# A change to a kernel

A Trainium2 kernel in Tile. Each change is traced through the code before it is run; then its result is given, and at the end why.

## The inputs

From the reference program:

~~~python
kernel_name = 'mk_adaln_d2_jaxref_r8_197e6f'
~~~

The reference program's inputs, by name, type and shape:

~~~text
L0_attn_x: float32 [16, 256, 128]
L0_attn_Wqkv: float32 [128, 384]
L0_attn_bqkv: float32 [384]
L0_attn_Wout: float32 [128, 128]
L0_attn_bout: float32 [128]
L0_attn_rel_emb: float32 [511, 8]
L0_ffn_router_w: float32 [128, 16]
L0_ffn_router_b: float32 [16]
L0_ffn_gate_up_proj: float32 [16, 128, 256]
L0_ffn_gate_up_bias: float32 [16, 256]
L0_ffn_down_proj: float32 [16, 128, 128]
L0_ffn_down_bias: float32 [16, 128]
L0_c: float32 [16, 128]
L0_wmod: float32 [128, 768]
L1_attn_Wk: float32 [128, 1024]
L1_attn_Wv: float32 [128, 1024]
L1_attn_Wo: float32 [1024, 128]
L1_attn_gate: float32 [16, 2]
L1_attn_freqs: float32 [16, 64]
L1_ffn_W_r: float32 [128, 128]
L1_ffn_W_k: float32 [128, 128]
L1_ffn_W_v: float32 [128, 128]
L1_ffn_mu_r: float32 [128]
L1_ffn_mu_k: float32 [128]
L1_c: float32 [16, 128]
L1_wmod: float32 [128, 768]
~~~

## The kernel

This version passes the check below. Parts that the changes do not touch are left out, as marked.

~~~python
import math
import struct
from contextlib import ExitStack
import concourse.bass as bass
import concourse.tile as tile
from concourse import mybir
from concourse.bass import ts
from concourse.masks import make_identity
from concourse._compat import with_exitstack
F32 = mybir.dt.float32
AF = mybir.ActivationFunctionType
ALU = mybir.AluOpType
# ... lines 13 to 15 left out
P = 128
B, T, D = 16, 256, 128
NIT = T // P
NCH = B // 2
EPS = 1e-5
NH, DH = 16, 8
NU, NS = 2, 2
NR = NU * NS
ONES = 16
QSCALE = 1.0 / math.sqrt(DH)
ROUTED = (2, 7)
NE, TOPK = 16, 4
ALPHA, LIMIT = 1.702, 7.0
# ... lines 29 to 34 stand in the diff
TWO_PI_IN = 6.283185
PI_IN = 3.1415925
TWO_PI_HI = 6.28125
TWO_PI_LO = TWO_PI - TWO_PI_HI
@with_exitstack
def tile_adaln_two_layers(ctx: ExitStack, tc: tile.TileContext, a: dict, out: bass.AP):
    nc = tc.nc
    const = ctx.enter_context(tc.tile_pool(name="const", bufs=1))
    small = ctx.enter_context(tc.tile_pool(name="small", bufs=4))
    later_loads = []
    def load(name, shape, src, later=False):
        t = const.tile(shape, F32, tag=name, name=name)
        if later:
            later_loads.append(lambda: nc.sync.dma_start(t, src))
# ... lines 49 to 51 left out
    ident = const.tile([P, P], F32, tag="ident", name="ident")
# ... lines 53 to 58 left out
    half_pi = const.tile([P, 1], F32, tag="half_pi", name="half_pi")
# ... lines 60 to 96 left out
    for b in range(4, B, 2):
        later_loads.append(lambda b=b: (load_x(b), load_x(b + 1)))
    freqs = load("freqs", [P, NJ], a["freqs"], later=True)
    gates = const.tile([P, NJ, 2], F32, tag="gates", name="gates")
    by_parity = a["gate"].rearrange("(j two) c -> two j c", two=2)
    for i in range(2):
        later_loads.append(
            lambda i=i: nc.sync.dma_start(gates[i * 64 : (i + 1) * 64], by_parity[i].partition_broadcast(64))
        )
    wr_now = load("wr_now", [P, D], a["WrT"], later=True)
    wk_now = load("wk_now", [P, D], a["WkT"], later=True)
# ... lines 108 to 110 left out
    def gated(dst, src, pool, tag):
        shape = list(dst.shape)
        sign = pool.tile(shape, F32, tag=f"{tag}_sign", name=f"{tag}_sign")
        nc.vector.tensor_scalar(sign, src, 0.0, 2.0, ALU.is_ge, ALU.mult)
        size = pool.tile(shape, F32, tag=f"{tag}_size", name=f"{tag}_size")
# ... lines 116 to 121 stand in the diff
        half = pool.tile([P, B], F32, tag=f"silu_half{n}", name=f"silu_half{n}")
        nc.vector.tensor_scalar(half, c, 0.5, None, ALU.mult)
        sc = pool.tile([P, B], F32, tag=f"silu{n}", name=f"silu{n}")
        nc.scalar.activation(sc, c, AF.Tanh, scale=0.5)
        nc.vector.scalar_tensor_tensor(sc, sc, 1.0, half, ALU.add, ALU.mult)
        return sc
    def modulation(n, wmod, sc, ks, psum):
        pm = psum.tile([P, len(ks), B], F32, tag="m", name=f"pmod{n}_{ks[0]}")
        for i, k in enumerate(ks):
            nc.tensor.matmul(pm[:, i, :], wmod[:, ts(k, D)], sc, start=True, stop=True)
        nc.vector.tensor_copy(mod[n][:, ks[0] : ks[-1] + 1, :], pm)
        for k in (1, 4):
            if k in ks:
                nc.vector.tensor_scalar(mod[n][:, k, :], mod[n][:, k, :], 1.0, None, ALU.add)
    def figures(c, tag):
        stats = small.tile([P, 4, nc.vector.BN_STATS_DIM], F32, tag="stats", name=f"stats_{tag}_{c}")
        mv = small.tile([P, 4, nc.vector.BN_AGGR_DIM], F32, tag="mv", name=f"mv_{tag}_{c}")
# ... lines 139 to 142 left out
    def normalizer(c, mv, pool, tag):
# ... lines 144 to 146 left out
        off = pool.tile([P, 4], F32, tag=f"mean_{tag}", name=f"mean_{tag}_{c}")
# ... lines 148 to 150 left out
    def normed(c, scale_off, pool, tag, place="hn3"):
        rstd, off = scale_off
        hn = pool.tile([P, 4, D], F32, tag=place, name=f"hn_{tag}_{c}")
        for i in range(4):
            nc.scalar.activation(
# ... lines 156 to 158 left out
                bias=off[:, i : i + 1],
                scale=rstd[:, i : i + 1],
            )
        return hn
    def turned(c, hn, psum, tag):
        pt = psum.tile([P, 4, P], F32, tag="m", name=f"pln_{tag}_{c}")
        for i in range(4):
            nc.tensor.transpose(pt[:, i, :], hn[:, i, :], ident)
        return pt
    def modulated(c, pt, shift, scale, dsts):
        for k in range(2):
            b = 2 * c + k
            nc.scalar.activation(
                dsts[k],
                pt[:, 2 * k : 2 * k + 2, :].rearrange("p i t -> p (i t)"),
                AF.Identity,
                bias=mod[1][:, shift, b : b + 1],
                scale=mod[1][:, scale, b : b + 1],
# ... lines 177 to 183 stand in the diff
            for i in range(parts):
                later_loads.append(lambda i=i: nc.sync.dma_start(t[:, ts(i, n), :], src[:, ts(i, n), :]))
            return t
        w_gu = load_moe("w_gu", [P, NE, 2 * D], a["gate_up"].rearrange("e h f -> h e f"), 8)
        b_gu = load_moe("b_gu", [P, 2, NE], a["gate_up_b"], 1)
        w_dn = load_moe("w_dn", [P, NE, D], a["down"].rearrange("e i h -> i e h"), 4)
        logits = moe_in.tile([P, 4 * NCH, NE], F32, tag="logits", name="logits")
        scores_of = moe_in.tile([P, 4 * NCH, NE], F32, tag="scores", name="scores")
        score = [scores_of[:, 4 * c : 4 * c + 4, :] for c in range(NCH)]
        logit = [logits[:, 4 * c : 4 * c + 4, :] for c in range(NCH)]
        def route(c, rt):
            m = 4 * (c - ROUTED[ROUTED.index(c) - 1] if c != ROUTED[0] else c + 1)
            lg = logits[:, 4 * c + 4 - m : 4 * c + 4, :]
            shape = [P, m, NE]
            def tl(nm):
                return rt.tile([P, m, NE], F32, tag=f"rt_{nm}", name=f"rt_{nm}_{c}", bufs=2 if nm == "left" else None)
            def tl1(nm, k=0):
                return rt.tile([P, m], F32, tag=f"rt_{nm}", name=f"rt_{nm}_{c}_{k}")
            def wide(t):
                return t.unsqueeze(2).to_broadcast(shape)
            left, top = lg, None
            for k in range(TOPK):
# ... lines 206 to 209 left out
                at = tl("at")
                nc.vector.tensor_tensor(at, left, wide(most), ALU.is_equal)
                nc.vector.tensor_tensor(at, at, ramp.unsqueeze(1).to_broadcast(shape), ALU.mult)
                yield "late"
                first = tl1("first", k)
                nc.vector.tensor_reduce(first, at, AX.X, ALU.max)
                nc.vector.tensor_tensor(at, at, wide(first), ALU.is_equal)
                yield "late"
                rest = tl("left")
                nc.vector.scalar_tensor_tensor(rest, at, GONE, left, ALU.mult, ALU.add)
                left = rest
            yield "late"
# ... lines 222 to 224 left out
            nc.vector.tensor_tensor(e, lg, wide(top), ALU.subtract)
            nc.scalar.activation(e, e, AF.Exp)
            nc.vector.tensor_tensor(e, e, chosen, ALU.mult)
            yield "late"
            total = tl1("total")
            nc.vector.tensor_reduce(total, e, AX.X, ALU.add)
            nc.vector.reciprocal(total, total)
            nc.vector.tensor_tensor(scores_of[:, 4 * c + 4 - m : 4 * c + 4, :], e, wide(total), ALU.mult)
# ... lines 233 to 239 stand in the diff
            for i in range(4):
                nc.tensor.transpose(psc[:, i, :], score[c][:, i, :], ident)
            scTs[c] = cross.tile([NE, 2 * T], F32, tag="scT", name=f"scT_{c}")
            nc.scalar.activation(scTs[c], psc.rearrange("e i t -> e (i t)"), AF.Copy, scale=1.0 / ALPHA)
            rows_[c] = dram.tile([NE, 2 * T], F32, tag="rows", name=f"scores_{c}")
            nc.sync.dma_start(rows_[c], scTs[c])
        def widened(q):
            c, h = divmod(q, NE // SOME)
            wide[q] = wide_pool.tile([P, SOME, 2 * T], F32, tag="wide", name=f"wide_{q}")
            nc.sync.dma_start(wide[q], rows_[c][h * SOME : (h + 1) * SOME, :].partition_broadcast(P))
        with ExitStack() as scope:
            ap = scope.enter_context(tc.tile_pool(name="attn", bufs=2))
            ap1 = scope.enter_context(tc.tile_pool(name="attn1", bufs=1))
            rt = scope.enter_context(tc.tile_pool(name="route", bufs=2))
            p_m = scope.enter_context(tc.tile_pool(name="pa_m", bufs=8, space=bass.MemoryType.PSUM))
            scope.enter_context(tc.manual_schedule(engines=IN_ORDER | {ENG.SP}))
            home = {"psum": p_m}
            def bank(shape, nm):
                return home["psum"].tile(shape, F32, tag="m", name=nm)
            v_aug = [ap1.tile([P, 4, NH, 32], F32, tag=f"v_aug{i}", name=f"v_aug{i}") for i in range(2)]
            maxima = [ap1.tile([P, NIT, 32], F32, tag=f"maxima{i}", name=f"maxima{i}") for i in range(3)]
            SOON = B - 4
# ... lines 262 to 278 left out
            def rest_of_setup():
# ... lines 280 to 291 left out
                bias = ap1.tile([P, D], F32, tag="bias", name="bias")
# ... lines 293 to 298 left out
                for q in range(4):
                    yield "late"
                    gates, biases = ga[SOON if q == 3 else 0]
# ... lines 302 to 328 left out
            def with_maxima(n, mx):
                b, r = rounds[n]
                c, k = divmod(b, 2)
                turned = ap.tile([P, NIT, 32], F32, tag="turned", name=f"turned_{n}", bufs=3)
                nc.vector.transpose(turned.rearrange("p i t -> p (i t)"), mx.rearrange("p i t -> p (i t)"))
                row = qs[c][r].rearrange("(g x) k t -> x g k t", x=32)[ONES, :, k, :]
                row = row.rearrange("g (i m t) -> m g i t", i=NIT, m=4)
# ... lines 336 to 355 left out
            def values(n, e):
# ... lines 357 to 360 left out
                at = 256 * u + 16 * s
# ... lines 362 to 384 left out
                hn = cross.tile([P, 4, D], F32, tag="hn4", name=f"hn_{tag}_{c}")
# ... lines 386 to 403 left out
            def scaled(c, hn, shift, scale, dst, tag):
                pt = bank([P, 4, P], f"pln_{tag}_{c}")
                for i in range(4):
                    nc.tensor.transpose(pt[:, i, :], hn[:, i, :], ident)
                for k in range(2):
                    b = 2 * c + k
                    nc.scalar.activation(
# ... lines 411 to 413 left out
                        bias=mod[0][:, shift, b : b + 1],
                        scale=mod[0][:, scale, b : b + 1],
# ... lines 416 to 419 left out
            def projected(c, hT, of):
                n = of.stop - of.start
                h2 = hT[:, of, :].rearrange("p k t -> p (k t)")
                at = f"{c}_{of.start}"
                for u in range(NU):
# ... lines 425 to 435 left out
                    pk = bank([P, n, T], f"pk_{at}_{u}")
# ... lines 437 to 448 left out
                pv = bank([P, 2 * n, D], f"pv_{at}")
# ... lines 450 to 460 left out
            def project_first(k, hT):
# ... lines 462 to 467 left out
                rstd, off = (small.tile([P, NIT], F32, tag=f"{nm}_1", name=f"{nm}_a0_{k}") for nm in ("rstd", "off"))
# ... lines 469 to 472 left out
                hn = cross.tile([P, NIT, D], F32, tag="hn4", name=f"hn_a0_{k}")
# ... lines 474 to 480 left out
                pt = bank([P, NIT, P], f"pln_a0_{k}")
                for i in range(NIT):
                    nc.tensor.transpose(pt[:, i, :], hn[:, i, :], ident)
                nc.scalar.activation(
# ... lines 485 to 487 left out
                    bias=mod[0][:, 0, k : k + 1],
                    scale=mod[0][:, 1, k : k + 1],
                )
                yield from projected(0, hT, slice(k, k + 1))
            def attn_end(b):
                o = outs.pop(b)
                yield "end"
                pt = bank([P, NIT, NU, P], f"pot_{b}")
# ... lines 496 to 502 left out
                on = cross.tile([P, NIT, NH, DH], F32, tag="heads", name=f"heads_{b}")
# ... lines 504 to 514 left out
                py = bank([P, NIT, D], f"py_{b}")
# ... lines 516 to 544 left out
            tasks = []
# ... lines 546 to 573 left out
            for n in range(len(rounds) + LAG + 1):
# ... lines 575 to 587 left out
                if n > LAG:
                    values(n - LAG - 1, es.pop(n - LAG - 1))
                take_step("mid")
                take_step("end")
                take_step("take", True)
# ... lines 593 to 600 stand in the diff
                take_step("after", True)
                take_step("late")
                if n == 1:
                    filled(1, nc.gpsimd)
                    later_constants()
# ... lines 606 to 612 stand in the diff
            nc.sync.dma_start(t, src)
# ... lines 614 to 619 stand in the diff
            mp3 = scope.enter_context(tc.tile_pool(name="moe3", bufs=3))
# ... lines 621 to 629 stand in the diff
                c, e = divmod(n, NE)
                h2 = hT2[c].rearrange("p k t -> p (k t)")
                pg = p_g.tile([P, N], F32, tag="g", name=f"pg_{n}")
                nc.tensor.matmul(pg, w_gu[:, e, 0 : 2 * D : 2], h2, start=True, stop=True)
                pu = p_u.tile([P, N], F32, tag="u", name=f"pup_{n}")
                nc.tensor.matmul(pu, w_gu[:, e, 1 : 2 * D : 2], h2, start=True, stop=True)
                g = mp3.tile([P, N], F32, tag="g", name=f"g_{n}")
                nc.vector.tensor_scalar(g, pg, b_gu[:, 0, e : e + 1], LIMIT, ALU.add, ALU.min)
                u = mp3.tile([P, N], F32, tag="u", name=f"u_{n}", bufs=4)
                nc.scalar.activation(u, pu, AF.Identity, bias=b_gu[:, 1, e : e + 1])
                nc.scalar.activation(pg, g, AF.Silu, scale=ALPHA)
                nc.gpsimd.tensor_scalar(u, u, LIMIT, -LIMIT, ALU.min, ALU.max)
                work[n] = pg, u
            def act(n):
                c, e = divmod(n, NE)
                pg, u = work.pop(n)
                nc.vector.scalar_tensor_tensor(u, u, 1.0, pg, ALU.add, ALU.mult)
                nc.gpsimd.tensor_tensor(u, u, wide[n // SOME][:, n % SOME, :], ALU.mult)
# ... lines 648 to 662 left out
            def into_stream(c, o):
                pt = p_m.tile([P, 2, NIT, D], F32, tag="m", name=f"pmo_{c}")
                for k in range(2):
                    for i in range(NIT):
                        nc.tensor.transpose(pt[:, k, i, :], o[:, k, ts(i, P)], ident)
                for k in range(2):
                    b = 2 * c + k
                    nc.vector.tensor_tensor(x[b], pt[:, k], x[b], ALU.add)
            times = late.tile([P, T], F32, tag="v_first1", name="times")
            nc.gpsimd.iota(times, [[1, T]], base=0, channel_multiplier=0, allow_small_or_imprecise_dtypes=True)
            def prepare():
                cT1 = mp.tile([P, B], F32, tag="cT1", name="cT1", bufs=1)
                nc.sync.dma_start(cT1, a["c1T"])
                wmod1 = late.tile([P, 6 * D], F32, tag="phasor1", name="wmod1")
# ... lines 677 to 680 left out
                yield
                modulation(1, wmod1, sc1, tuple(range(6)), p_m)
                yield
                gated(gaT1, mod[1][:, 2, :], behind, "ga1")
                yield
# ... lines 686 to 692 stand in the diff
                    yield
                    turns = mp.tile([P, 2, T], F32, tag="turns", name=f"turns{p}", bufs=1)
                    nc.scalar.activation(turns, theta, AF.Copy, bias=ROUND, scale=1.0 / TWO_PI)
                    yield
                    nc.scalar.activation(turns, turns, AF.Copy, bias=-ROUND)
                    yield
                    for part in (TWO_PI_HI, TWO_PI_LO):
                        nc.vector.scalar_tensor_tensor(theta, turns, -part, theta, ALU.mult, ALU.add)
# ... lines 701 to 713 stand in the diff
                    nc.scalar.activation(t, w, AF.Copy, scale=rest)
# ... lines 715 to 729 stand in the diff
            def first_steps():
                flat = hTs[0].rearrange("p k t -> p (k t)")
                for n in range(2):
                    another(late)
                    yield
                    yield from past_others()
                    pv = p_m.tile([P, 2, T], F32, tag="m", name=f"pv1_{n}")
                    nc.tensor.matmul(pv, w_v1[:, ts(n, P)], flat, start=True, stop=True)
                    v = late.tile([P, 2, T], F32, tag=f"v_first{n}", name=f"v_{n}")
                    nc.scalar.copy(v, pv)
                    firsts[n] = {"v": v}
                    yield
                    yield from past_others()
                    pk = p_m.tile([P, 2, T], F32, tag="m", name=f"pk1_{n}")
                    nc.tensor.matmul(pk, w_k1[:, ts(n, P)], flat, start=True, stop=True)
                    whole = mp.tile([P, 2, T], F32, tag="turns", name=f"whole_{n}", bufs=1)
                    nc.scalar.activation(whole, pk, AF.Copy, bias=ROUND)
                    off = whole
                    nc.vector.scalar_tensor_tensor(off, whole, ROUND, pk, ALU.subtract, ALU.subtract)
                    cs = phasor[n]
                    yield
                    nc.scalar.activation(cs[:, 1, :, 1:], off, AF.Sin, scale=-TWO_PI_IN)
                    yield
                    nc.scalar.activation(off, off, AF.Abs)
                    yield
                    nc.scalar.activation(cs[:, 0, :, 1:], off, AF.Sin, bias=half_pi, scale=-TWO_PI_IN)
                w = firsts[0]
                v2 = w["v"].unsqueeze(1).to_broadcast(both)
                for nm, bind in (
                    ("pos", rotor[:, 0, :, :].unsqueeze(2).to_broadcast(both)),
                    ("assoc", phasor[0][:, :, :, 0:T]),
                ):
                    w[nm] = late.tile(both, F32, tag=f"bound_first_{nm}", name=f"bound_{nm}_0")
                    for s in range(2):
                        yield
                        yield
                        nc.gpsimd.tensor_tensor(w[nm][:, s], v2[:, s], bind[:, s], ALU.mult)
            hTs, figs, hns = {}, {}, {}
# ... lines 768 to 774 stand in the diff
                nc.scalar.activation(cos, sin, AF.Abs)
                nc.scalar.activation(cos, cos, AF.Sin, bias=half_pi, scale=-1.0)
                nc.scalar.activation(sin, sin, AF.Sin)
            both = [P, 2, 2, T]
            firsts = {}
            phasor = []
            def another(pool):
                i = len(phasor)
                phasor.append(pool.tile([P, 2, 2, T + 1], F32, tag=f"phasor{i}", name=f"phasor{i}"))
# ... lines 784 to 789 stand in the diff
            home.update(psum=p_m)
            def last_end():
                c = NCH - 1
                for place in attn_end(2 * c + 1):
                    yield
                    if place != "end":
                        yield
                mv = figures(c, "f0")
                yield
                f = normalizer(c, mv, small, "f0")
                yield
                yield
                hn = normed(c, f, lp, "f0")
                yield
                scaled(c, hn, 3, 4, hT2[c], "f0")
                yield
                yield
                pl = routed(c)
# ... lines 808 to 822 stand in the diff
                    gate_up(n)
                if 1 <= n <= total:
                    act(n - 1)
                if 3 <= n <= total + 2:
                    down(n - 3)
                c, e = divmod(n, NE)
                if e == 2 and c:
                    o = chunk_end1(c - 1)
                if e == 3 and 1 <= c < NCH:
                    into_stream(c - 1, o)
                if e == 5 and c:
                    mv = figures(c - 1, "a1")
                if e == 7 and c:
                    figs[c - 1] = normalizer(c - 1, mv, fp, "a1")
                if e == 7 and 1 <= c < NCH - 1:
# ... lines 838 to 849 stand in the diff
        p_mem, p_keep, ps_m, p_out, p_x = (
            scope.enter_context(tc.tile_pool(name=nm, bufs=n, space=bass.MemoryType.PSUM))
            for nm, n in (("ph_mem", 1), ("ph_keep", 1), ("ph_m", 2), ("ph_out", 1), ("ph_x", 2))
        )
        scope.enter_context(tc.manual_schedule(engines=IN_ORDER))
        two_ones = struct.unpack("<f", struct.pack("<I", 0x3F803F80))[0]
        keep_words = p_keep.tile([P, 4, T // 2], F32, tag="keep", name="keep")
        nc.vector.memset(keep_words, two_ones)
        nc.vector.memset(keep_words[:, :, 0:1], 1.0)
# ... lines 859 to 865 stand in the diff
            pk = ps_m.tile([P, 2 * T], F32, tag="m", name=f"pk1_{n}")
            pv = ps_m.tile([P, 2 * T], F32, tag="m", name=f"pv1_{n}")
            whole = hp.tile([P, 2 * T], F32, tag="whole", name=f"whole_{n}")
            v = hp.tile([P, 2, T], F32, tag="v", name=f"v_{n}")
            def keys():
                nc.tensor.matmul(pk, w_k1[:, ts(j, P)], hT, start=True, stop=True)
                nc.scalar.activation(whole, pk, AF.Copy, bias=ROUND)
            def values():
                nc.tensor.matmul(pv, w_v1[:, ts(j, P)], hT, start=True, stop=True)
                nc.scalar.copy(v.rearrange("p k t -> p (k t)"), pv)
            keys()
            values()
            work[n] = {"pk": pk, "whole": whole, "v": v}
        def phases(n):
            w = work[n]
            off = hp.tile([P, 2, T], F32, tag="off", name=f"off_{n}")
            flat = off.rearrange("p k t -> p (k t)")
            nc.vector.scalar_tensor_tensor(flat, w["whole"], ROUND, w["pk"], ALU.subtract, ALU.subtract)
            w["off"] = off
        def cosines(n):
            off = work[n]["off"]
            cs = phasor[n % 3]
# ... lines 888 to 892 left out
        def binders(n):
            w = work[n]
            v2 = w["v"].unsqueeze(1).to_broadcast(both)
            for nm, bind in (("pos", rot(n)), ("assoc", phasor[n % 3][:, :, :, 0:T])):
                w[nm] = hp.tile(both, F32, tag=f"bound_{nm}", name=f"bound_{nm}_{n}")
                nc.gpsimd.tensor_tensor(w[nm], v2, bind, ALU.mult)
        def summed(n, nm, dst):
            nc.vector.tensor_tensor_scan(
                dst.rearrange("p s k t -> p (s k t)"),
                keep.rearrange("p s t -> p (s t)"),
                work[n][nm].rearrange("p s k t -> p (s k t)"),
                0.0,
                ALU.mult,
                ALU.add,
            )
        def out_project(n, i, w, m):
            c, j = steps[n]
            if c not in pos:
                pos[c] = p_out.tile([P, 2 * T], F32, tag="out", name=f"pout_{c}")
            for k in range(2):
                nc.tensor.matmul(
                    pos[c],
# ... lines 915 to 921 stand in the diff
            o = hp.tile([P, 2, T], F32, tag="oT3", name=f"oT3_{c}")
            for k in range(2):
                b = 2 * c + k
                nc.scalar.activation(o[:, k, :], po[:, ts(k, T)], AF.Identity, scale=gaT1[:, b : b + 1])
            return o
        def with_tokens_first(c, o, nm, home=None):
            pool, tag = home or (p_x, "m")
            pt = pool.tile([P, 2, NIT, D], F32, tag=tag, name=f"{nm}_{c}")
            for k in range(2):
                for i in range(NIT):
                    nc.tensor.transpose(pt[:, k, i, :], o[:, k, ts(i, P)], ident)
            return pt
        def into_stream(b, pt):
            for i in range(NIT):
                nc.vector.scalar_tensor_tensor(
                    x[b][:, i, :], pt[:, i, :], inv_sqrt_t[:, i : i + 1], x[b][:, i, :], ALU.mult, ALU.add
                )
# ... lines 939 to 943 left out
        mix = {}
        def mixed(c, w_now, w_before, nm, p=None):
            hz = shifted[c % 2]
            if p is None:
                p = p_x.tile([P, 2, T], F32, tag="m", name=f"{nm}_{c}")
            nc.tensor.matmul(p, w_now, hz[:, :, 1:], start=True, stop=False)
            nc.tensor.matmul(p, w_before, hz[:, :, 0:T], start=False, stop=True)
            mix[c] = p
        def mix_means(c, pool=hp):
            total, less = (pool.tile([P, 4], F32, tag=f"{nm}_f1", name=f"{nm}_f1_{c}") for nm in ("total", "less"))
            unused = hp.tile([P, D], F32, tag="unused", name=f"unused_{c}", bufs=1)
            for i in range(4):
                nc.scalar.activation(unused, x[2 * c + i // 2][:, i % 2, :], AF.Copy, accum_out=total[:, i : i + 1])
            nc.scalar.activation(less, total, AF.Copy, scale=-1.0 / D)
            mix[c] = unused, less
        def mix_figures(c, pool=hp):
            unused, less = mix[c]
            off = pool.tile([P, 4], F32, tag="off_f1", name=f"off_f1_{c}")
            for i in range(4):
                nc.scalar.activation(
                    unused,
                    x[2 * c + i // 2][:, i % 2, :],
                    AF.Square,
                    bias=less[:, i : i + 1],
                    accum_out=off[:, i : i + 1],
                )
            nc.scalar.activation(off, off, AF.Copy, bias=EPS, scale=1.0 / D)
            mix[c] = less, off
        def mix_spread(c, pool=hp):
            less, off = mix[c]
            rstd = pool.tile([P, 4], F32, tag="rstd_f1", name=f"rstd_f1_{c}")
            nc.gpsimd.tensor_tensor(rstd, off, neg_half4, ALU.pow)
            nc.gpsimd.tensor_tensor(less, less, rstd, ALU.mult)
            mix[c] = rstd, less
        def mix_norm(c):
            mix[c] = normed(c, mix[c], hp, "f1", "hn_f1")
        def mix_tokens(c):
            hz = shifted[c % 2]
            modulated(c, mix[c], 3, 4, [hz[:, k, 1:] for k in range(2)])
        def mix_squares(c):
            ka = hp.tile([P, 2, T], F32, tag="ka", name=f"ka_{c}")
            nc.scalar.activation(ka, mix[c], AF.Relu)
            nc.scalar.activation(ka, ka, AF.Square)
            mix[c, "ka"] = ka
        def mix_sigmoid(c):
            r = hp.tile([P, 2, T], F32, tag="r", name=f"r_{c}")
            nc.scalar.activation(r, mix[c], AF.Tanh, scale=0.5)
            for k in range(2):
                half = gbT1[:, 2 * c + k : 2 * c + k + 1]
                nc.scalar.activation(r[:, k, :], r[:, k, :], AF.Identity, bias=half, scale=half)
            mix[c, "r"] = r
        def mix_values(c, pv=None):
            if pv is None:
                pv = p_x.tile([P, 2, T], F32, tag="m", name=f"pv2_{c}")
            nc.tensor.matmul(pv, w_v, mix.pop((c, "ka")), start=True, stop=True)
            mix[c] = pv
        def mix_gated(c, k):
            pv, r = mix[c], mix[c, "r"]
            nc.vector.tensor_tensor(r[:, k, :], pv[:, k, :], r[:, k, :], ALU.mult)
        def mix_out(b, pt):
            nc.vector.tensor_tensor(x[b], pt, x[b], ALU.add)
            nc.sync.dma_start(out[b].rearrange("(i p) d -> p i d", p=P), x[b])
        def last_half(b, o, psum):
# ... lines 1007 to 1012 left out
            pt = bank("pho")
# ... lines 1014 to 1022 left out
            rstd, off = tile_("rstd", (P, NIT)), tile_("off", (P, NIT))
# ... lines 1024 to 1036 left out
            nc.scalar.activation(
# ... lines 1038 to 1040 left out
                bias=mod[1][:, 3, b : b + 1],
                scale=mod[1][:, 4, b : b + 1],
            )
            yield
            pk, pr = bank("pk2", (P, T)), None
            nc.tensor.matmul(pk, wk_now, hz[:, 1:], start=True, stop=False)
            nc.tensor.matmul(pk, wk_before, hz[:, 0:T], start=False, stop=True)
            ka = tile_("ka")
            nc.scalar.activation(ka, pk, AF.Relu)
            nc.scalar.activation(ka, ka, AF.Square)
            pr = bank("pr2", (P, T))
            nc.tensor.matmul(pr, wr_now, hz[:, 1:], start=True, stop=False)
            nc.tensor.matmul(pr, wr_before, hz[:, 0:T], start=False, stop=True)
            yield
            r = tile_("r")
            nc.scalar.activation(r, pr, AF.Tanh, scale=0.5)
            nc.scalar.activation(r, r, AF.Identity, bias=gbT1[:, b : b + 1], scale=gbT1[:, b : b + 1])
            pv = bank("pv2", (P, T))
            nc.tensor.matmul(pv, w_v, ka, start=True, stop=True)
            nc.vector.tensor_tensor(r, pv, r, ALU.mult)
            yield
            py = bank("py2")
            for i in range(NIT):
                nc.tensor.transpose(py[:, i, :], r[:, ts(i, P)], ident)
# ... lines 1065 to 1089 stand in the diff
                m_assoc = hp.tile(both, F32, tag="sum_assoc", name=f"sum_assoc_{n}", bufs=3)
                work[n]["m"] = m_assoc
                if n:
                    summed(n, "assoc", m_assoc)
                summed(n, "pos", mem)
                if n and n + 2 <= last:
                    phases(n + 2)
                nc.vector.tensor_tensor(m_pos, mem, rot(n), ALU.mult)
                if n == 0:
                    summed(n, "assoc", m_assoc)
            if 1 <= n <= last + 1:
                m = work.pop(n - 1)["m"]
                nc.gpsimd.tensor_tensor(m, m, phasor[(n - 1) % 3][:, :, :, 1:], ALU.mult)
            if n + 1 <= last:
                binders(n + 1)
            if 1 <= n <= last + 1:
# ... lines 1106 to 1117 stand in the diff
                cosines(n + 2)
            if n < last:
# ... lines 1120 to 1127 stand in the diff
                    nc.vector.tensor_tensor(x[b], pt[:, k], x[b], ALU.add)
            if n == 3:
                mix_means(NCH - 1, fp)
            if n == 4:
                mix_figures(NCH - 1, fp)
# ... lines 1133 to 1158 stand in the diff
        for part in range(6):
            for half in halves:
                next(half)
            if part == 0:
                mixed(gone, wr_now, wr_before, "pr2", left[:, 0])
                mix_sigmoid(gone)
                mix_values(gone, left[:, 1])
            if part == 1:
                for k in range(2):
                    mix_gated(gone, k)
                py = with_tokens_first(gone, mix.pop((gone, "r")), "py2", (p_out, "out"))
            if part == 2:
                for k in range(2):
                    mix_out(2 * gone + k, py[:, k])
# ... lines 1173 to 1246 left out
~~~

## The check

Each version is built for the chip and then run in the instruction-level simulator with its race detector on. The run must end, and the outputs must be finite and agree with the reference within bounds. A version can fail by a data race, a semaphore race, a deadlock, NaN or inf, wrong values, a read of memory that it has not written, or a refusal by the build. The simulator fills memory that was never written with NaN and refuses most reads of bytes that still belong to an earlier tile. Tile gives a tile its slot at its first write; tiles of one tag take their slots in the order in which the code first writes them, while other ready work may be reordered; a deadlock over slots is found when the kernel is built.

## Change 1, to the kernel above

~~~diff
--- before.py
+++ after.py
@@ -29,6 +29,8 @@
 GONE = -3.0e38
 HD = 1024
 NJ = HD // P
+AHEAD = NCH - 1
+PARTS = [NJ - 1 if c < AHEAD else NJ for c in range(NCH)]
 PHASE = 10.0
 ROUND = 12582912.0
 TWO_PI = 2.0 * math.pi
@@ -116,6 +118,7 @@
         nc.vector.scalar_tensor_tensor(size, sign, 1.0, src, ALU.subtract, ALU.mult)
         nc.vector.tensor_scalar(size, size, 0.25, None, ALU.max)
         nc.vector.scalar_tensor_tensor(dst, sign, 1.0, size, ALU.subtract, ALU.mult)
+    hT2 = [const.tile([P, 2, T], F32, tag=f"hT2_{c}", name=f"hT2_{c}") for c in range(NCH)]
     mod = [const.tile([P, 6, B], F32, tag=f"mod{n}", name=f"mod{n}") for n in range(2)]
     gbT0, gaT1, gbT1 = (const.tile([P, B], F32, tag=nm, name=nm) for nm in ("gbT0", "gaT1", "gbT1"))
     def silu(n, c, pool):
@@ -177,7 +180,6 @@
             )
     with ExitStack() as moe_scope:
         moe_in = moe_scope.enter_context(tc.tile_pool(name="moe_in", bufs=1))
-        hT2 = [moe_in.tile([P, 2, T], F32, tag=f"hT2_{c}", name=f"hT2_{c}") for c in range(NCH)]
         def load_moe(name, shape, src, parts):
             t = moe_in.tile(shape, F32, tag=name, name=name)
             n = shape[1] // parts
@@ -233,7 +235,7 @@
         cross = moe_scope.enter_context(tc.tile_pool(name="cross", bufs=2))
         wide_pool = moe_scope.enter_context(tc.tile_pool(name="wide", bufs=3))
         dram = moe_scope.enter_context(tc.tile_pool(name="moe_dram", bufs=2, space=bass.MemoryType.DRAM))
-        SOME = 4
+        SOME = 2
         scTs, rows_, wide = {}, {}, {}
         def spread_scores(c, psum):
             psc = psum.tile([NE, 4, P], F32, tag="m", name=f"psc_{c}")
@@ -593,8 +595,8 @@
                 if later_loads:
                     later_loads.pop(0)()
                 if n == len(rounds) - 1:
-                    widened(0)
-                    widened(1)
+                    for q in range(2):
+                        widened(q)
                 if n < LAG:
                     for place in ("mid", "end", "take"):
                         take_step(place)
@@ -606,7 +608,7 @@
             take_step("take", True)
         setup_pool.__exit__(None, None, None)
         late = ctx.enter_context(tc.tile_pool(name="late", bufs=1, side="right"))
-        lp = ctx.enter_context(tc.tile_pool(name="norm1", bufs=2, side="right"))
+        lp = ctx.enter_context(tc.tile_pool(name="norm1", bufs=1, side="right"))
         fp = ctx.enter_context(tc.tile_pool(name="figures1", bufs=NCH, side="right"))
         def load_late(name, shape, src):
             t = late.tile(shape, F32, tag=name, name=name)
@@ -614,6 +616,7 @@
             return t
         w_k1 = load_late("w_k1", [P, HD], a["Wk"])
         w_v1 = load_late("w_v1", [P, HD], a["Wv"])
+        w_last = load_late("w_last", [P, D], a["Wo"][HD - P :, :])
         w_assoc = load_late("w_assoc", [P, NJ, D], a["Wo"].rearrange("(j p) f -> p j f", p=P))
         with ExitStack() as scope:
             mp = scope.enter_context(tc.tile_pool(name="moe", bufs=2))
@@ -621,9 +624,13 @@
             behind = scope.enter_context(tc.tile_pool(name="behind", bufs=1))
             p_g, p_u, p_acc, p_m = (
                 scope.enter_context(tc.tile_pool(name=nm, bufs=n, space=bass.MemoryType.PSUM))
-                for nm, n in (("pe_g", 3), ("pe_u", 2), ("pe_acc", 2), ("pe_m", 1))
+                for nm, n in (("pe_g", 3), ("pe_u", 2), ("pe_acc", 1), ("pe_m", 1))
             )
+            p_sum = scope.enter_context(tc.tile_pool(name="pe_sum", bufs=1, space=bass.MemoryType.PSUM))
             scope.enter_context(tc.manual_schedule(engines=IN_ORDER))
+            sums = p_sum.tile([P, 2, T], F32, tag="sum", name="sums")
+            nc.vector.memset(sums[:, 0, 0:1], 1.0)
+            keep_all, row = sums[:, 0, 0:1].to_broadcast([P, T]), sums[:, 1, :]
             N = 2 * T
             accs, work = {}, {}
             def gate_up(n):
@@ -686,7 +693,7 @@
                 gated(gbT1, mod[1][:, 5, :], behind, "gb1")
                 nc.vector.tensor_scalar(gbT1, gbT1, 0.5, None, ALU.mult)
                 yield
-                for p in range(NJ // 2):
+                def angles(p):
                     theta = mp.tile([P, 2, T], F32, tag="theta", name=f"theta{p}", bufs=1)
                     for k in range(2):
                         nc.scalar.activation(theta[:, k, :], times, AF.Copy, scale=freqs[:, 2 * p + k : 2 * p + k + 1])
@@ -701,13 +708,18 @@
                         yield
                     nc.vector.tensor_scalar(rotor[:, 2 * p : 2 * p + 2, 1, :], theta, PI_IN, -PI_IN, ALU.min, ALU.max)
                     yield
+                yield from angles(NJ // 2 - 1)
+                for h in range(2):
+                    nc.scalar.activation(w_k1[:, ts(h, 512)], w_k1[:, ts(h, 512)], AF.Copy, scale=PHASE / TWO_PI)
+                    yield
+                turn_rotor(NJ - 1)
+                yield
+                for p in range(NJ // 2 - 1):
+                    yield from angles(p)
                 for j in range(NJ):
                     for w, i in ((w_pos, 0), (w_assoc, 1)):
                         nc.scalar.activation(w[:, j, :], w_assoc[:, j, :], AF.Copy, scale=gates[:, j, i : i + 1])
                         yield
-                for h in range(2):
-                    nc.scalar.activation(w_k1[:, ts(h, 512)], w_k1[:, ts(h, 512)], AF.Copy, scale=PHASE / TWO_PI)
-                    yield
                 for w, mu, rest, t in ((wr_now, mu_r, rest_r, wr_before), (wk_now, mu_k, rest_k, wk_before)):
                     nc.gpsimd.tensor_scalar(rest, mu, -1.0, 1.0, ALU.mult, ALU.add)
                     yield
@@ -715,15 +727,60 @@
                     yield
                     nc.scalar.activation(w, w, AF.Copy, scale=mu)
                     yield
-                tokens(0)
-                yield
-                pt = turned(0, hns.pop(0), p_m, "a1")
-                yield
-                into_tokens(0, pt)
-                for j in range(NJ):
-                    yield
+                for j in range(NJ - 1):
                     turn_rotor(j)
+                    yield
                 yield from first_steps()
+            def part_ahead(c):
+                j = NJ - 1
+                tokens(c)
+                yield
+                yield
+                into_tokens(c, turned(c, hns.pop(c), p_m, "a1"))
+                yield
+                flat = hTs[c].rearrange("p k t -> p (k t)")
+                v = cross.tile([P, 2, T], F32, tag="o", name=f"v_ahead_{c}")
+                pv = p_m.tile([P, 2, T], F32, tag="m", name=f"pv0_{c}")
+                nc.tensor.matmul(pv, w_v1[:, ts(j, P)], flat, start=True, stop=True)
+                nc.scalar.copy(v, pv)
+                bound = {}
+                def bind(nm, k, s, by):
+                    t = cross.tile([P, T], F32, tag=("heads", "y")[s], name=f"bound_ahead_{nm}_{c}_{k}_{s}")
+                    nc.gpsimd.tensor_tensor(t, v[:, k, :], by, ALU.mult)
+                    bound[nm, k, s] = t
+                def read(nm, k, s, i, probe):
+                    dst = totals[c][:, k, :]
+                    nc.vector.tensor_tensor_scan(row, keep_all, bound.pop((nm, k, s)), 0.0, ALU.mult, ALU.add)
+                    first = i == 0 and s == 0
+                    nc.vector.scalar_tensor_tensor(
+                        dst if first else row, row, gates[:, j, i : i + 1], probe, ALU.mult, ALU.mult
+                    )
+                    if not first:
+                        nc.vector.tensor_tensor(dst, row, dst, ALU.add)
+                cs = late.tile([P, 2, 2, T + 1], F32, tag="phasor_ahead", name=f"phasor_ahead_{c}")
+                nc.gpsimd.memset(cs[:, :, :, 0:1], 0.0)
+                pieces = [
+                    ("pos", k, s, 0, rotor[:, j, s, :], rotor[:, j, s, :]) for k in range(2) for s in range(2)
+                ] + [("assoc", k, s, 1, cs[:, s, k, 0:T], cs[:, s, k, 1:]) for k in range(2) for s in range(2)]
+                many = 2 if c == AHEAD - 1 else 1
+                def go(i):
+                    for q in pieces[max(i - 1, 0) * many : i * many]:
+                        read(*q[:4], q[5])
+                    for q in pieces[i * many : (i + 1) * many]:
+                        bind(*q[:3], q[4])
+                for i in range(8 // many + 1):
+                    yield
+                    if i == 0:
+                        pk = p_m.tile([P, 2, T], F32, tag="m", name=f"pk0_{c}")
+                        nc.tensor.matmul(pk, w_k1[:, ts(j, P)], flat, start=True, stop=True)
+                        off = cross.tile([P, 2, T], F32, tag="hn4", name=f"off_ahead_{c}")
+                        nc.scalar.activation(off, pk, AF.Copy, bias=ROUND)
+                        nc.vector.scalar_tensor_tensor(off, off, ROUND, pk, ALU.subtract, ALU.subtract)
+                    if i == 1:
+                        nc.scalar.activation(cs[:, 1, :, 1:], off, AF.Sin, scale=-TWO_PI_IN)
+                        nc.scalar.activation(off, off, AF.Abs)
+                        nc.scalar.activation(cs[:, 0, :, 1:], off, AF.Sin, bias=half_pi, scale=-TWO_PI_IN)
+                    go(i)
             def past_others():
                 while at["step"] % NE in (3, 7):
                     yield
@@ -768,7 +825,7 @@
             def tokens(c):
                 hns[c] = normed(c, figs.pop(c), lp, "a1")
             def into_tokens(c, pt):
-                hTs[c] = lp.tile([P, 2, T], F32, tag="hT3", name=f"hT3_{c}")
+                hTs[c] = hT2[c]
                 modulated(c, pt, 0, 1, [hTs[c][:, k, :] for k in range(2)])
             def turn_rotor(j):
                 cos, sin = rotor[:, j, 0, :], rotor[:, j, 1, :]
@@ -784,6 +841,7 @@
                 nc.gpsimd.memset(phasor[i][:, :, :, 0:1], 0.0)
             rotor = late.tile([P, NJ, 2, T + 1], F32, tag="rotor", name="rotor")[:, :, :, 0:T]
             w_pos = late.tile([P, NJ, D], F32, tag="w_pos", name="w_pos")
+            totals = [late.tile([P, 2, T], F32, tag=f"total{c}", name=f"total{c}") for c in range(AHEAD)]
             rest_r, rest_k = (late.tile([P, 1], F32, tag=f"rest_{n}", name=f"rest_{n}") for n in "rk")
             wr_before, wk_before = (late.tile([P, D], F32, tag=f"w{n}_before", name=f"w{n}_before") for n in "rk")
             ready = prepare()
@@ -808,15 +866,9 @@
                 yield
                 with_bias(c, pl)
                 yield from route(c, behind)
-            tasks.append([None, last_end(), 1])
-            def go_on():
-                for t in tasks[:1]:
-                    try:
-                        next(t[1])
-                    except StopIteration:
-                        tasks.remove(t)
+            last_steps = last_end()
             total = NCH * NE
-            at = {}
+            at, ahead = {}, []
             for n in range(total + 4):
                 at["step"] = n
                 if n < total:
@@ -838,12 +890,16 @@
                     spread_scores(c + 1, p_m)
                 if n % SOME == 0 and n + 2 * SOME < total:
                     widened(n // SOME + 2)
-                if n >= 1:
-                    go_on()
-                if n > 2 * NE:
+                if n > 6:
+                    next(last_steps, None)
+                if n > 0:
                     next(ready, None)
+                if e == 8 and 1 <= c <= AHEAD:
+                    ahead.append(part_ahead(c - 1))
+                for steps_ in ahead:
+                    next(steps_, None)
                 if n == total:
-                    assert next(ready, None) is None
+                    assert all(next(t, None) is None for t in [ready, last_steps, *ahead])
     with ExitStack() as scope:
         hp = scope.enter_context(tc.tile_pool(name="holo", bufs=2))
         hp1 = scope.enter_context(tc.tile_pool(name="holo1", bufs=1))
@@ -859,7 +915,7 @@
         keep = keep_words.bitcast(mybir.dt.bfloat16)
         another(hp1)
         pos, work = {}, firsts
-        steps = [(c, j) for c in range(NCH) for j in range(NJ)]
+        steps = [(c, j) for c in range(NCH) for j in range(PARTS[c])]
         def projected(n):
             c, j = steps[n]
             hT = hTs[c].rearrange("p k t -> p (k t)")
@@ -915,7 +971,11 @@
                     w[:, j, :],
                     m[:, k, :, :].rearrange("p k t -> p (k t)"),
                     start=(j == 0 and i == 0 and k == 0),
-                    stop=(j == NJ - 1 and i == (n < len(steps) - 1) and k == 1),
+                    stop=(j == PARTS[c] - 1 and i == (n < len(steps) - 1) and k == 1),
+                )
+            if i == 0 and j == 1 and c < AHEAD:
+                nc.tensor.matmul(
+                    pos[c], w_last, totals[c].rearrange("p k t -> p (k t)"), start=False, stop=False
                 )
         def gated_out(c):
             po = pos.pop(c)
@@ -1065,25 +1125,24 @@
             mix_out(b, py)
             yield
         last = len(steps) - 1
+        begin = [sum(PARTS[:c]) for c in range(NCH)]
         for n in range(last + 2):
-            c, j = divmod(n, NJ)
-            now = c - 1 if 1 <= c <= NCH - 1 and j >= 2 else None
-            mixing = now is not None
-            gone = c - 2 if c >= 2 else None
+            c, j = steps[n] if n <= last else (NCH, 0)
+            place = {n - begin[m + 1]: m for m in (c - 2, c - 1) if 0 <= m < NCH - 1 and n <= last}
             if n + 2 <= last:
                 projected(n + 2)
             if n == 0:
                 pt = with_tokens_first(NCH - 1, o, "pmo")
             if j == 1 and c:
                 pho = with_tokens_first(c - 1, o, "pho")
-            if j == 4 and c + 1 < NCH:
+            if j == 4 and AHEAD <= c + 1 < NCH:
                 into_tokens(c + 1, pt_tokens)
-            if gone is not None and j == 1:
-                mix_sigmoid(gone)
-            if mixing and j == 5:
-                mix_norm(now)
-            if mixing and j == 6:
-                mix_tokens(now)
+            if 9 in place:
+                mix_sigmoid(place[9])
+            if 5 in place:
+                mix_norm(place[5])
+            if 6 in place:
+                mix_tokens(place[6])
             if n <= last:
                 mem = p_mem.tile(both, F32, tag="mem", name=f"mem_{n}")
                 m_pos = hp.tile(both, F32, tag="m_pos", name=f"m_pos_{n}")
@@ -1106,12 +1165,12 @@
                 out_project(n - 1, 1, w_assoc, m)
                 if n == last + 1:
                     out_project(last, 0, w_pos, m_pos)
-            if mixing and j == 7:
-                mixed(now, wk_now, wk_before, "pk2")
-            if gone is not None and j == 0 and n < last:
-                mixed(gone, wr_now, wr_before, "pr2")
-            if gone is not None and j == 1:
-                mix_values(gone)
+            if 7 in place:
+                mixed(place[7], wk_now, wk_before, "pk2")
+            if 8 in place:
+                mixed(place[8], wr_now, wr_before, "pr2")
+            if 9 in place:
+                mix_values(place[9])
             if n + 2 <= last:
                 if n == 0:
                     phases(n + 2)
@@ -1120,8 +1179,8 @@
                 out_project(n, 0, w_pos, m_pos)
             if j == 0 and c:
                 o = gated_out(c - 1)
-            if mixing and j == 7:
-                mix_squares(now)
+            if 7 in place:
+                mix_squares(place[7])
             if n == 0:
                 for k in range(2):
                     b = 2 * (NCH - 1) + k
@@ -1133,26 +1192,29 @@
             if n == 5:
                 mix_spread(NCH - 1, fp)
                 figs[NCH - 1] = mix.pop(NCH - 1)
-            if j in (1, 2) and c:
-                into_stream(2 * (c - 1) + j - 1, pho[:, j - 1])
-            if j == 1 and c + 1 < NCH and n > 1 or n == 2:
+            if j == 1 and c:
+                for k in range(2):
+                    into_stream(2 * (c - 1) + k, pho[:, k])
+            if j == 1 and AHEAD <= c + 1 < NCH:
                 tokens(c + 1)
-            if mixing and j == 2:
-                mix_means(now)
-            if j == 3 and c + 1 < NCH:
+            if 2 in place:
+                mix_means(place[2])
+            if j == 3 and AHEAD <= c + 1 < NCH:
                 pt_tokens = turned(c + 1, hns.pop(c + 1), p_x, "a1")
-            if mixing and j == 3:
-                mix_figures(now)
-            if gone is not None and j in (3, 4):
-                mix_gated(gone, j - 3)
-            if mixing and j == 4:
-                mix_spread(now)
-            if mixing and j == 5:
-                mix[now] = turned(now, mix[now], p_x, "f1")
-            if gone is not None and j == 5:
-                py = with_tokens_first(gone, mix.pop((gone, "r")), "py2")
-            if gone is not None and j in (6, 7):
-                mix_out(2 * gone + j - 6, py[:, j - 6])
+            if 3 in place:
+                mix_figures(place[3])
+            for k in range(2):
+                if 10 + k in place:
+                    mix_gated(place[10 + k], k)
+            if 4 in place:
+                mix_spread(place[4])
+            if 11 in place:
+                py = with_tokens_first(place[11], mix.pop((place[11], "r")), "py2")
+            if 5 in place:
+                mix[place[5]] = turned(place[5], mix[place[5]], p_x, "f1")
+            for k in range(2):
+                if 12 + k in place:
+                    mix_out(2 * place[12 + k] + k, py[:, k])
         gone = NCH - 2
         left = p_mem.tile(both, F32, tag="mem", name="left")
         halves = [last_half(2 * (NCH - 1) + k, o, (p_x, ps_m)[k]) for k in range(2)]
~~~

### Trace

1. The diff, hunk by hunk.
- Constants: `AHEAD = 7`, `PARTS = [7]*7 + [8]`.
- `hT2` moves from `moe_in` to `const`: 8 x 2048 B.
- `SOME` goes 4 to 2, so `wide` tiles shrink 8192 to 4096 B, three slots; `widened(0)`, `widened(1)` stay.
- `norm1` has one slot instead of two; `w_last` is new.
- PSUM: `pe_acc` 2 to 1, new `pe_sum` with `sums`, `keep_all`, `row`.
- `prepare`: angles 3 first, `w_k1` scaled and rotor 7 turned early; `tokens(0)` removed.
- `part_ahead(c)`: head block 7 of chunks 0..6, accumulated into `totals[c]`, using `cross` tags `o`, `heads`, `y`, `hn4`.
- `into_tokens` writes `hT2[c]`.
- Generators: `last_steps` from n=7, `ready` from n=1, `ahead` from e=8.
- Last phase: `steps` by `PARTS`, one more matmul, mixing driven by `place`.

2. PSUM in the expert phase. `sums` is 2 x 256 x 4 = 2048 B, one bank. 3 + 2 + 1 + 1 + 1 = 8 banks, as 3 + 2 + 2 + 1 before.

3. Is one accumulator slot enough? At n=16c+2, `down(n - 3)` is expert 15 of chunk c-1, and `chunk_end1(c - 1)` follows in that trip. `down(16c)` comes at n=16c+3. The new first write is later in code than the old accumulator's reader, so it waits on nothing issued after it. The body of `down` is left out.

4. Wide scores. At even n, `widened(n//2+2)` runs. At n=0 it makes 2; at n=2 it makes 3, which takes slot of 0; `act(1)`, the last reader of 0, stands earlier in that trip. Middle, n=60: q=32, chunk 4, `h` = 0, needs `rows_[4]`. In general chunk c+1 is first needed at e=12; with four per tile it was e=8, so whatever trip holds `spread_scores(c+1, p_m)` has more room. Last: n=122 gives q=63, and 128/2=64 tiles exist. `divmod(q, 8)` agrees.

5. Does the later `last_end` still write the scores in time? `ROUTED` gives route(7) m=20, thus chunks 3 to 7, and `spread_scores(3)` runs in chunk 2, n=32+e. After `attn_end` there are 7 yields (1, 2, 1, 2, 1), then route with at least 2 per k plus 2; a third per k may be in lines 206-209, so about 10 to 14. `attn_end` is partly left out. With three or four more places at two steps each, the end falls near n=7+30=37. The trip of the spread was at most e=8, so n<=40. The margin is thin and cannot be closed by printed lines; nothing printed shows an overrun.

6. `lp` with one slot for `hn3`. `last_end` writes it with `normed(c, f, lp, "f0")` and reads it one step later. By the same estimate this is near n=18 to 20. `part_ahead(0)` starts at n=24 and its transposes are at n=26. The ahead tiles themselves are 16 trips apart, read two trips after the write. No hold across another write follows. Chunk 7's `tokens` comes in the last phase.

7. `hT2[c]` reuse. `part_ahead(c-1)` begins at n=16c+8 and writes `hT2[c-1]` at n=16c+10; the last gate/up read of it was n=16c-1. `first_steps` needs `hTs[0]`, set at n=26. `ready` has about 4 + 6 + 3 + 18 + 16 + 6 + 7 = 60 yields before `first_steps`, so n is about 60. It then needs some 25 to 30 trips with `past_others`; below 128.

8. Sources of `part_ahead(0)`. By n=24 `ready` has passed modulation(1), six steps of `angles(3)`, two `w_k1` scalings and `turn_rotor(7)`, about 14 trips. `angles(0..2)` write blocks 0..5 only, so block 7 stays turned. Block 6's angle is written by angles(3), turned once in `range(NJ - 1)`. `figs[c-1]` is set at e=7, one trip before e=8, for c=7 as well. `mod[1]` is written.

9. Trips of `part_ahead`. e=8 tokens, e=10 `into_tokens`, then v after the yield at e=11, i=0 at e=12. For many=1, i=8 is e=4 of the next chunk. i=0 binds piece 0; i=1 reads it and binds piece 1; i=4 binds the first assoc piece, after `cs` was filled at i=1. For c=6, many=2: i=0 at n=124, i=4 at n=128; i=2 binds assoc pieces 4 and 5. `go(4)` reads pieces 6, 7. All eight are read. The assert at n=128 only advances finished generators.

10. `cross` slots. `heads` carries s=0, `y` s=1; each pair lives one trip. `v_ahead` takes `o` from e=11 to next e=3; `chunk_end1`'s output would be the second `o` tile if it shares that tag; two slots hold them. `off_ahead` dies at i=1. `phasor_ahead` has one slot: its last read at e=4 precedes the memset at e=11 or 12. Tile 256 x 4 B equals the known `heads` shape.

11. `p_m`, one slot. `pv`, `pk` and the `turned` tile are each consumed in the same step. `pl` of `last_end` is held over one yield, probably near n=21 to 22; `into_stream(0)` is at n=19. Could it collide with `modulation(1)` now that `ready` is early? That runs at n=4, before n=7. Closed for the printed users.

12. Operand legality. The scan writes fp32 `row` in PSUM, reads `keep_all` (PSUM) and a bound tile (SBUF): one PSUM tensor input, the limit the Trainium skill's PSUM page gives. The next operation reads `row` and SBUF `probe`; the add reads `row` and SBUF `dst`. GpSimd operands `v`, `rotor`, `cs`, `t` are all SBUF. Only Vector touches the `sums` bank, so no bank collision. `keep_all` has its one element memset to 1.0, giving a running sum over T restarted per (k, s) by initial 0.0.

13. Values. The old path has v*bind, running sum, times probe, then a matmul with Wo rows scaled by `gates[:, j, i]`. The new one scales each row by the same gate and uses raw `w_last`, rows 896..1023, same partitions as block 7. First piece per k is pos, s=0, which overwrites `dst`; three more add. Assoc binds with columns 0:T and probes with 1:, as before. Column 0 is memset.

14. Accumulation. The `w_last` matmul is issued after block 1's i=0 matmuls, start=False; start was at block 0. Stop is block 6, i=1 for chunks 0..6. 512 columns fit one bank.

15. The `place` table. Chunk c, m=c-1 gives keys 0..6; m=c-2 gives 7..13. Chunk 7 has eight steps: m=6 reaches 7, m=5 reaches 14, no duplicate. `p_x`: j=0 pk2, j=1 pho and pr2 (pk2 already read), j=2 sigmoid reads pr2 before pv2 is made, j=4 gated precedes py, j=5 f1 tile beside py, j=6 both read. For c=6 `pt_tokens` at j=3 sits beside pv2 and is read at j=4 before py. Never three. `mix_squares` for m=6 runs at j=7, then the tail takes over.

16. `tokens(7)` at n=43 uses `figs[7]` from n=5; `into_tokens(7)` at n=46 precedes `projected(49)` at n=47. `rot(n)` is in left-out lines; if it takes j from `steps`, it follows the change.

17. Space, expert phase. Added: totals 14336, `phasor_ahead` 4112, `w_last` 512 = 18960. Freed: wide 12288, `hn3` 2048, `hT3` 4096 = 18432. Net +528 B before padding to 32 B; the total cannot be formed. The last phase gains about 28 KiB but loses the expert weights.

18. Weighing. No printed line fails. The riskiest new access is the rewriting of `hT2[c]` while other users run, closed by the append at `e == 8` of the next chunk. Remaining doubt is the generator timing of step 5, the unseen `rot`, and +528 B. The forecast is a pass.

Verdict before the run: it passes the check (chance of passing: 77 in 100).

### Result

The version passed the check. It also gave the right result on a Trainium2 chip.

## Why change 1 passed

A near version deadlocked:

~~~text
DeadlockException: Deadlock detected!
Tile wide_41_6316 (needed by I-6317, InstDMACopy from kernel.py::251) is waiting for a slot of tag 'wide' of pool 'wide' (bufs=4); all of that tag's slots are held by wide_37_6141, wide_38_6189, wide_39_6238, wide_40_6274.
Tile phasor_ahead_3_6301 (needed by I-6302, InstMemset from kernel.py::761) is waiting for a slot of tag 'phasor1' of pool 'late' (bufs=1); all of that tag's slots are held by phasor1_6144.
If the tiles on a line above must be live at the same time, raise bufs= for their tag or give some of them another tag.
  line 1305, in kernel: with _tile.TileContext(nc) as tc:
~~~

From that version to this one:

~~~diff
--- before.py
+++ after.py
@@ -234,5 +234,5 @@
             nc.vector.tensor_tensor(scores_of[:, 4 * c + 4 - m : 4 * c + 4, :], e, wide(total), ALU.mult)
         cross = moe_scope.enter_context(tc.tile_pool(name="cross", bufs=2))
-        wide_pool = moe_scope.enter_context(tc.tile_pool(name="wide", bufs=4))
+        wide_pool = moe_scope.enter_context(tc.tile_pool(name="wide", bufs=3))
         dram = moe_scope.enter_context(tc.tile_pool(name="moe_dram", bufs=2, space=bass.MemoryType.DRAM))
         SOME = 2
@@ -596,5 +596,5 @@
                     later_loads.pop(0)()
                 if n == len(rounds) - 1:
-                    for q in range(3):
+                    for q in range(2):
                         widened(q)
                 if n < LAG:
@@ -758,5 +758,5 @@
                     if not first:
                         nc.vector.tensor_tensor(dst, row, dst, ALU.add)
-                cs = late.tile([P, 2, 2, T + 1], F32, tag="phasor1", name=f"phasor_ahead_{c}")
+                cs = late.tile([P, 2, 2, T + 1], F32, tag="phasor_ahead", name=f"phasor_ahead_{c}")
                 nc.gpsimd.memset(cs[:, :, :, 0:1], 0.0)
                 pieces = [
@@ -889,6 +889,6 @@
                 if e == 7 and 1 <= c < NCH - 1:
                     spread_scores(c + 1, p_m)
-                if n % SOME == 0 and n + 3 * SOME < total:
-                    widened(n // SOME + 3)
+                if n % SOME == 0 and n + 2 * SOME < total:
+                    widened(n // SOME + 2)
                 if n > 6:
                     next(last_steps, None)
~~~

The weak place is the storage of `cs`. The passing line gives it a tag of its own, `tag="phasor_ahead"`, in the one-slot pool `late`. Each of its tiles is read for the last time before any next chunk's memset: filled from e=11, last read at e=4 of the next chunk at the latest.

The near version used `tag="phasor1"`. `another(late)` in `first_steps` also makes `phasor1`, and the last phase still reads it through `phasor[n % 3]`. The message shows `phasor_ahead_3_6301`, needed by memset I-6302, waiting while `phasor1_6144` holds the only slot. Its release needs reads that the code issues after that memset.

By the printed loops, the memset of chunk 3 falls at n=75. `wide_37` holds the scores for steps n=74 and n=75 (experts 10 and 11 of chunk 4), and `act(75)` multiplies by it on `nc.gpsimd` at n=76, behind the memset. The other waiting tile in the message, `wide_41_6316`, which waits with `wide_37_6141` held, is therefore likely a consequence; this takes Pool to be in `IN_ORDER`, whose members are left out.

The deciding rule comes from the message and the code: a one-slot tag cannot serve a new tile while an earlier one has readers later in the code that stand behind the new tile's first write by engine order or data. The build stopped, so no program reached a chip.

The trace in hindsight. The forecast was right. Step 10 decided it: it gave `phasor_ahead` one slot and ordered its last read before the next memset, but did not ask whether another tile shared the tag. Step 18 named `hT2[c]` as riskiest; the near run failed on the `cs` tag.

False step: step 7, "some 25 to 30 trips": `first_steps` prints 10 + 8 = 18 yields, plus at most 4 stalls from `past_others`, so 18 to 22. Two looser bounds: step 10's "e=11 or 12" is e=11, and step 5's "at most e=8" is e=7, n=39.

Steps 3, 5, 11 and 16 leaned on left-out lines. The pass settles the score timing, `rot` and the +528 B.

To carry over. When a repeated tile is put in a one-slot pool, list every tile of its tag and check that each one's last reader is issued before the next one's first write, or at least does not stand behind that write by engine order or data, readers in later phases included.
